# A change to a kernel

A Trainium2 kernel in raw Bass. Each change is traced through the code before it is run; then its result is given, and at the end why.

## The inputs

From the reference program:

~~~python
kernel_name = 'mk_xattn_ffn_d1_seqx_r4_ab06d1'
~~~

The reference program's inputs, by name, type and shape:

~~~text
x: float32 [4, 1024, 256]
ctx_1024: float32 [4, 64, 256]
mask_Bx1xSxS2_ik1: int32 [4, 1, 1024, 64]
L0_xattn_Wq: float32 [256, 256]
L0_xattn_bq: float32 [256]
L0_xattn_Wk: float32 [256, 16]
L0_xattn_bk: float32 [16]
L0_xattn_Wv: float32 [256, 16]
L0_xattn_bv: float32 [16]
L0_xattn_Wo: float32 [256, 256]
L0_xattn_bo: float32 [256]
L0_ffn_mix_kernel: float32 [3, 256]
L0_ffn_W1: float32 [9, 256, 64]
L0_ffn_b1: float32 [9, 64]
L0_ffn_W2: float32 [9, 64, 256]
L0_ffn_b2: float32 [9, 256]
L0_ffn_Wo1: float32 [256, 64]
L0_ffn_bo1: float32 [64]
L0_ffn_Wo2: float32 [64, 9]
L0_ffn_bo2: float32 [9]
L0_ffn_gamma: float32 [256]
L0_ffn_beta: float32 [256]
~~~

## The kernel

This version passes the check below. Parts that the changes do not touch are left out, as marked.

~~~python
from contextlib import ExitStack
import numpy as np
import concourse.bass as bass
from concourse import mybir
F32 = mybir.dt.float32
F32R = mybir.dt.float32r
BF16 = mybir.dt.bfloat16
I32 = mybir.dt.int32
ALU = mybir.AluOpType
ACT = mybir.ActivationFunctionType
AX = mybir.AxisListType
P = 128
B, S, D = 4, 1024, 256
SK = 64
H, DK = 16, 16
NPATH, DM = 9, 64
CH = 512
NJ = S // CH
# ... lines 19 to 28 left out
C_MI = C_D2 + 2 * SK
C_SM = C_MI + CH // 2
# ... lines 31 to 62 left out
def layer_program(nc, x, ctx, mask, Wq, bq, Wk, bk, Wv, bv, Wo, bo, mixk, W1, b1, W2, b2,
                  Wo1, bo1, Wo2, bo2, gamma, beta, consts, out):
    with ExitStack() as stack:
# ... lines 66 to 92 left out
        kst, ksth, kstl = sb("kst", [P, 2 * SK]), sb("ksth", [P, 2 * SK], F32R), sb("kstl", [P, 2 * SK], F32R)
# ... lines 94 to 100 left out
        mT = sb("mT", [P, NJ, CH], BF16)
# ... lines 102 to 107 left out
        qr, ql = sb("qr", [P, KD, CH], F32R), sb("ql", [P, KD, CH], F32R)
        mx = sb("mx", [P, NT, H])
        nm = sb("nm", [P, NT, 4, 2 * H], BF16)
        nmT = sb("nmT", [P, CH], BF16)
# ... lines 112 to 140 left out
        ps = stack.enter_context(nc.psum_tensor("ps", [P, 8, CH], F32))
        ident = cst[:, C_ID:C_ID + P]
        ident_b = cst[:, C_IB:C_IB + P // 2].bitcast(BF16)
        mask_ident = cst[:, C_MI:C_MI + CH // 2].bitcast(BF16)
        max_rows = cst[:, C_SM:C_SM + 2 * SK].bitcast(BF16)
        def bf16_bank(bank):
            return ps[:, bank, 0:CH // 2].bitcast(BF16)
        s_ident, s_rows, s_cst = sem("identity_loaded"), sem("score_constants_loaded"), sem("other_constants_loaded")
        s_ctx, s_wk, s_wq = sem("context_loaded"), sem("key_value_weights_loaded"), sem("wq_loaded")
        s_bq = sem("bq_loaded")
        s_wo_in, s_wf = sem("wo_loaded"), sem("ffn_weights_loaded")
        s_x = [sem(f"x_loaded{j}") for j in range(NJ)]
        s_m = [sem(f"mask_loaded{j}") for j in range(NJ)]
        s_bc32, s_bcr = sem("spread_constants_loaded"), sem("spread_constants_rounded")
        s_init = sem("memsets_done")
        s_wqh, s_wql, s_w1h, s_w1l = sem("wq_hi"), sem("wq_lo"), sem("w1_hi"), sem("w1_lo")
        s_w2h, s_w2l, s_ones = sem("w2_hi"), sem("w2_lo"), sem("b2_selector_ones")
        s_setup_pe, s_setup_v = sem("setup_products"), sem("setup_copies")
        s_km = sem("score_operands_built")
        s_ln1s, s_ln1p = sem("ln1_stats"), sem("ln1_mean_and_var")
        s_ln1v, s_ln1r, s_ln1b, s_ln1 = sem("ln1_var"), sem("ln1_rstd"), sem("ln1_bias"), sem("ln1_done")
        s_ln2s, s_ln2p = sem("ln2_stats"), sem("ln2_mean_and_var")
        s_ln2v, s_ln2r, s_ln2b, s_ln2 = sem("ln2_var"), sem("ln2_rstd"), sem("ln2_bias"), sem("ln2_done")
        s_ln3s, s_ln3p = sem("ln3_stats"), sem("ln3_mean_and_var")
        s_ln3v, s_ln3r, s_ln3 = sem("ln3_var"), sem("ln3_rstd"), sem("ln3_done")
        s_ln1d = sem("first_ln1_upper_tiles")
        s_mb, s_xb = sem("mask_bias"), sem("x_plus_bo")
        s_mTp, s_mT = sem("maskT_in_psum"), sem("maskT_copied")
        s_xTp, s_xTh, s_xTl = sem("xT_in_psum"), sem("xT_hi"), sem("xT_lo")
        s_qp, s_q, s_qr, s_ql = sem("q_in_psum"), sem("q_copied"), sem("q_rounded"), sem("q_remainder")
        s_kr = sem("keys_rounded_and_whole")
        s_sn, s_mx = sem("scores_for_max"), sem("max_taken")
        s_nmh, s_nm = sem("negmax_hi"), sem("negmax_split")
        s_nTp, s_nT = sem("negmaxT_in_psum"), sem("negmaxT_copied")
        s_st, s_e = sem("scoresT_in_psum"), sem("exp_done")
        s_o, s_dn, s_osb = sem("pv_in_psum"), sem("denominators_in_psum"), sem("pv_copied")
        s_inv, s_invh = sem("denominators_inverted"), sem("inverse_rounded")
        s_rd, s_bc, s_oT = sem("inverse_split"), sem("inverse_spread"), sem("attn_normalised")
        s_wo, s_x1 = sem("wo_in_psum"), sem("x1_done")
        s_x2p, s_x2T = sem("x2T_in_psum"), sem("x2T_copied")
        s_early1, s_early2, s_early, s_earlyh = sem("early_one_term"), sem("early_two_terms"), sem("early_mixed"), sem("early_hi")
        s_earlyl, s_edge = sem("early_lo"), sem("last_column_products")
        s_mix1, s_mix2, s_xm = sem("mix_one_term"), sem("mix_two_terms"), sem("mixed")
        s_xmh, s_xml = sem("mixed_hi"), sem("mixed_lo")
        s_f, s_fa, s_fv = sem("ffn_slot_filled"), sem("ffn_slot_read_by_act"), sem("ffn_slot_read_by_dve")
        s_th = sem("tanh_taken")
        s_gsum, s_gmax, s_gcand, s_oh = sem("gate_sum"), sem("gate_max"), sem("gate_cand"), sem("onehot")
        s_x1b, s_yg, s_yo = sem("x1_plus_beta"), sem("times_gamma"), sem("out_ready")
        s_lf, s_lfa, s_lfv = sem("last_ffn_filled"), sem("last_ffn_read_by_act"), sem("last_ffn_read_by_dve")
        s_lhh, s_lhl, s_lones = sem("last_selected_hi"), sem("last_selected_lo"), sem("last_b2_selector_ones")
        s_lyg, s_lx1b, s_lyo = sem("last_times_gamma"), sem("last_x1_plus_beta"), sem("last_out_ready")
        s_tb, s_tn, s_tg, s_ty = sem("tail_bias"), sem("tail_normalised"), sem("tail_times_gamma"), sem("tail_out_ready")
        s_xh2f, s_hh, s_hl = sem("xh2_kept"), sem("selected_hi"), sem("selected_lo")
        s_out = [sem(f"out_stored{j}") for j in range(NJ)]
        def at(b, per_row, n):
            return b * per_row + n
        xr = x.rearrange("b (j k p) d -> p b j k d", p=P, k=NT)
# ... lines 198 to 203 stand in the diff
            return slice(64 * a, 64 * a + 64)
        def banks_for_max(n, f):
            return (6, 2) if n and not f else (2, 4)
        def row_broadcast(vec, n, parts=P):
            return vec.rearrange("(o n) -> o n", o=1).broadcast_to([parts, n])
        HALVES = ((0, 1), (2, 3))
        LAST_GROUPS = ((0, 1), (2,), (3,))
        BEFORE_TAIL = NJ * (B - 1)
        TAIL_LN = (ln3, ln2)
        NFA, NFV, NU = NM, NM + 3, 2 * NM + 3
        class Path:
            def __init__(self, filled, read_by_act, read_by_dve, hi_done, lo_done):
                self.s_f, self.s_fa, self.s_fv, self.s_hh, self.s_hl = filled, read_by_act, read_by_dve, hi_done, lo_done
            def filled(self, b, j, use):
                return self.count(b, j, NU, self.uses.index(use) + 1)
            def read_by_act(self, b, j, n):
                return self.count(b, j, NFA, n)
            def read_by_dve(self, b, j, n):
                return self.first + self.count(b, j, NFV, n)
        class Usual(Path):
            uses = ["h0", "h4", "h1", "gate", "rep0", "h2", "h3", "rep1", "rep2", "rep3", "rep4", "w2a", "w2b"]
            by_act = [u in ("h4", "h0", "h1", "h2", "h3") for u in uses]
            w2 = HALVES
            first = 1
            def count(self, b, j, per, n):
                return at(b, NJ * per, j * per + n)
            def bank(self, j, use):
                return 6 + (j * NU + self.uses.index(use)) % 2
            def h(self, m, rows=slice(0, P)):
                return hs[rows, m, :]
            def selected(self, m, r):
                return hs[0:r, m, :] if m < 4 else h4s[0:r, :]
            def hi(self, m, r):
                return hmh[0:r, m, :]
            def lo(self, m, r):
                return hml[0:r, m, :]
            def x(self, k):
                return xh2f[:, k, :]
        class BehindSteps(Usual):
            uses = ["h0", "h4", "h1", "gate", "h2", "h3", "rep0", "rep1", "rep2", "rep3", "rep4", "w2a", "w2b"]
            by_act = [u in ("h4", "h0", "h1", "h2", "h3") for u in uses]
        class Last(Path):
            uses = ["h4", "h0", "h1", "gate", "h2", "h3", "rep0", "rep1", "rep2", "rep3", "rep4", "w2a", "w2b", "w2c"]
            banks = {"h4": 4, "h0": 0, "h1": 1, "h2": 2, "h3": 3, "gate": 5, "rep0": 0, "rep1": 1, "rep2": 2, "rep3": 3,
                     "rep4": 4, "w2a": 5, "w2b": 0, "w2c": 1}
            w2 = LAST_GROUPS
            first = 0
            def count(self, b, j, per, n):
                return n
            def bank(self, j, use):
                return self.banks[use]
            def h(self, m, rows=slice(0, P)):
                return e[rows, m, :]
            def selected(self, m, r):
                return e[0:r, m, :] if m < 4 else e[0:r, 5, :]
            def hi(self, m, r):
                return lhh[0:r, m, :] if m < 4 else xTh[0:r, 0, :]
            def lo(self, m, r):
                return qr[0:r, m, :] if m < KD else lhl[0:r, m - KD, :] if m < 4 else xTl[0:r, 0, :]
            def x(self, k):
                group = [k in tiles for tiles in self.w2].index(True)
                i = self.w2[group].index(k)
                return ps[:, self.banks[("w2a", "w2b", "w2c")[group]], i * D:(i + 1) * D]
# ... lines 267 to 273 left out
        def _(sp):
# ... lines 275 to 323 left out
            for half in range(2):
                h = slice(2 * half, 2 * half + 2)
                sp.wait_ge(s_ty, half + 1)
                sp.dma_start(outr[:, B - 1, 0, h], y[:, h, :]).then_inc(s_out[0], 16)
                sp.wait_ge(s_lyo, half + 1)
# ... lines 329 to 332 left out
        def _(pe):
# ... lines 334 to 380 left out
                pe.wait_ge(s_q, at(b, NJ * KD, j * KD))
                pe.wait_ge(s_qr, at(b, NJ, j))
                for c in range(KD):
                    if bank == 0:
                        pe.wait_ge(s_x2T, at(b, NJ * KD, (j - 2) * KD + c + 1))
                    for k in range(NT):
                        mm = nc.tensor.transpose(ps[:, bank + c, k * P:(k + 1) * P], xh1[:, k, c * P:(c + 1) * P], ident)
                    mm.then_inc(s_xTp, 1)
                if first:
                    mask_transposed(b, j, mask_bank)
            def wq(b, j, bank, first_f=False):
                pe.wait_ge(s_xTl, at(b, NJ, j + 1))
                if first_f:
                    pe.wait_ge(s_x1, at(b, 2 * NJ, 2 * j - 2))
                elif bank == 0:
                    pe.wait_ge(s_x2T, at(b, NJ * KD, (j - 1) * KD))
                for m in range(KD):
                    ms = slice(m * P, (m + 1) * P)
                    two_pass(ps[:, bank + m, :], (lambda k: wqh[:, k, ms], lambda k: wql[:, k, ms]), lambda k: xTh[:, k, :])
                    third_pass(ps[:, bank + m, :], lambda k: wqh[:, k, ms], lambda k: xTl[:, k, :]).then_inc(s_qp, 1)
            def scores_for_max(b, j, k, banks):
                if k == 0:
                    pe.wait_ge(s_qr, at(b, NJ, j + 1))
                    pe.wait_ge(s_km, at(b, 3, 1))
                    pe.wait_ge(s_mT, at(b, NJ, j + 1))
                if banks[k % 2] == 2 and k < 2:
                    pe.wait_ge(s_rd, at(b, NJ, j))
                if banks[k % 2] == 4 and k < 2:
                    pe.wait_ge(s_oT, at(b, 2 * NJ, 2 * j))
                if banks[k % 2] == 6 and k < 2:
                    pe.wait_ge(s_q, at(b, NJ * KD, (j + 1) * KD))
                if k >= 2:
                    pe.wait_ge(s_mx, at(b, NJ * NT, j * NT + k - 1))
                ks = slice(k * P, (k + 1) * P)
                bank = banks[k % 2]
                for a in range(2):
                    r = half_rows(a)
                    nc.tensor.matmul(ps[:, bank + a, :], mT[r, j, ks], mask_ident[r, :], start=True, stop=False)
                for m in range(KD):
                    for a in range(2):
                        r = half_rows(a)
                        mm = nc.tensor.matmul(ps[:, bank + a, m * 256:(m + 1) * 256], qr[r, m, ks], kmx[r, :],
                                              start=False, stop=(m == KD - 1))
                mm.then_inc(s_sn, 1)
            def negmax_transposed(b, j, bank, n):
                pe.wait_ge(s_nm, at(b, NJ, j + 1))
                if n:
                    pe.wait_ge(s_q, at(b, NJ * KD, (j + 1) * KD))
                for k in range(NT):
                    mm = nc.tensor.transpose(bf16_bank(bank)[:, k * P:(k + 1) * P], nm[:, k, :, :], ident_b)
                mm.then_inc(s_nTp, 1)
            def scores_transposed(b, j, t, front):
                if t == 0:
                    if front:
                        pe.wait_ge(s_mT, at(b, NJ, j + 2))
                    else:
                        pe.wait_ge(s_nT, at(b, NJ, j + 1))
# ... lines 438 to 459 stand in the diff
                if front and f:
                    pe.wait_ge(s_q, at(b, NJ * KD, (j + 2) * KD))
                else:
                    pe.wait_ge(s_x2T, at(b, NJ * KD, j * KD))
                for half in range(2):
                    pe.wait_ge(s_e, at(b, NJ * 4, j * 4 + 2 * half + 2))
                    for p in range(4):
                        mm = nc.tensor.matmul(ps[32 * p:32 * p + 32, half, :], vd[:, :], e[:, 4 * half + p, :],
                                              start=True, stop=True)
                mm.then_inc(s_o, 1)
                for p in range(NPAIR):
                    for k in range(NT):
                        mm = nc.tensor.matmul(ps[32 * k:32 * k + 32, 2, 0:P], cst[:, C_E + 32 * p:C_E + 32 * p + 32],
                                              e[:, p, k * P:(k + 1) * P], start=(p == 0), stop=(p == NPAIR - 1))
                mm.then_inc(s_dn, 1)
            def spread(b, j):
                pe.wait_ge(s_rd, at(b, NJ, j + 1))
                pe.wait_ge(s_osb, at(b, NJ, j + 1))
                for c in range(KD):
                    for k in range(NT):
                        mm = nc.tensor.matmul(ps[:, SPREAD_BANKS[k], c * P:(c + 1) * P], bc[quarter(k), c, :],
                                              rDs[quarter(k), :], start=True, stop=True)
                mm.then_inc(s_bc, 1)
            def project_out(b, j, tiles):
                pe.wait_ge(s_oT, at(b, 2 * NJ, 2 * j + tiles[0] // 2 + 1))
                for k in tiles:
                    for c in range(KD):
                        mm = nc.tensor.matmul(ps[:, k // 2, (k % 2) * D:(k % 2 + 1) * D], osb[:, c, k * P:(k + 1) * P],
                                              wo[:, c, :], start=(c == 0), stop=(c == KD - 1))
                mm.then_inc(s_wo, 1)
            def t2(b, j, bank=0):
                pe.wait_ge(s_x1, at(b, 2 * NJ, 2 * (j + 1)))
                pe.wait_ge(s_ln2, at(b, NJ, j + 1))
                for c in range(KD):
                    for k in range(NT):
                        mm = nc.tensor.transpose(ps[:, bank + c, k * P:(k + 1) * P], xh2[:, j, k, c * P:(c + 1) * P], ident)
                    mm.then_inc(s_x2p, 1)
            def take_slot(b, j, use, L):
                if L is last:
                    if use == "h4":
                        pe.wait_ge(s_x2T, at(b, NJ * KD, NJ * KD))
                        pe.wait_ge(s_oT, at(b, 2 * NJ, 2 * NJ))
                    elif use[:3] == "rep":
                        pe.wait_ge(L.s_fa, min(int(use[3]) + 2, NFA))
                    elif use == "w2a":
                        pe.wait_ge(L.s_fv, 1)
                    elif use == "w2b":
                        pe.wait_ge(L.s_fv, 2)
                    elif use == "w2c":
                        pe.wait_ge(L.s_fv, 3)
                else:
                    before = j * NU + L.uses.index(use) - 2
                    if before < 0:
                        pe.wait_ge(L.s_fv, L.read_by_dve(b, 0, before + 1))
                    else:
                        act = L.by_act[before % NU]
                        reads = sum(L.by_act[i % NU] == act for i in range(before + 1))
# ... lines 517 to 535 left out
            def rep(b, j, m, L=usual):
                o = take_slot(b, j, f"rep{m}", L)
                if m == 0:
                    pe.wait_ge(s_oh, at(b, NJ, j + 1))
                for k in range(NT):
                    ks = slice(k * P, (k + 1) * P)
                    for a in range(2):
                        p = 2 * m + a
                        if p < NPATH:
                            sel = oh[:, k, p:p + 1].broadcast_to([P, DM])
                            mm = nc.tensor.matmul(o[a * DM:(a + 1) * DM, ks], sel, ident_b, start=True, stop=True)
                        else:
                            mm = nc.tensor.matmul(o[DM:, ks], oh[:, k, :], ident_b,
                                                  start=True, stop=True)
                mm.then_inc(L.s_f, 1)
            def w2_product(b, j, k, terms, L=usual):
                group = [k in tiles for tiles in L.w2].index(True)
                use, i = ("w2a", "w2b", "w2c")[group], L.w2[group].index(k)
                if i == 0 and terms == "hi":
                    take_slot(b, j, use, L)
                o = ps[:, L.bank(j, use), i * D:(i + 1) * D]
                ks = slice(k * P, (k + 1) * P)
                for m in range(NM):
                    r = rows_of(m)
                    if terms == "hi":
                        if k == 0:
                            pe.wait_ge(L.s_hh, L.count(b, j, NM, m + 1))
                        nc.tensor.matmul(o, L.hi(m, r)[:, ks], w2h[0:r, m, :], start=(m == 0), stop=False)
                        nc.tensor.matmul(o, L.hi(m, r)[:, ks], w2l[0:r, m, :], start=False, stop=False)
                    else:
                        if k == 0:
                            pe.wait_ge(L.s_hl, L.first + L.count(b, j, NM, m + 1))
                        mm = nc.tensor.matmul(o, L.lo(m, r)[:, ks], w2h[0:r, m, :], start=False, stop=(m == NM - 1))
                if k == L.w2[group][-1] and terms == "lo":
                    mm.then_inc(L.s_f, 1)
            def w2_tiles(b, j, tiles, L=usual):
                for k in tiles:
                    w2_product(b, j, k, "hi", L)
                    w2_product(b, j, k, "lo", L)
            def step(n, front, f, after, late=None):
                banks = banks_for_max(n, f)
                fb = 0 if f else 6
                if n:
                    scores_transposed(*n, 0, front)
                if late:
                    wq(*front, fb, f)
                    t2(*late, 6 if f else 0)
                    scores_transposed(*n, 1, front)
                if f:
                    w1(*f, 0)
                    w1(*f, 4)
                if n and not late:
                    scores_transposed(*n, 1, front)
                if front and not late and n != (0, 0):
                    wq(*front, fb)
                if not n:
                    values()
                if f:
                    w1(*f, 1)
                    gate(*f)
                if n:
                    pv(*n, front, f)
                if f:
                    rep(*f, 0)
                    w1(*f, 2)
                    w1(*f, 3)
                elif front:
                    scores_for_max(*front, 0, banks)
                    scores_for_max(*front, 1, banks)
                if not n:
                    t1(*after, 6, 1)
                if n:
# ... lines 608 to 617 stand in the diff
                    scores_for_max(*front, 3, banks)
                if not n:
                    wq(*after, fb)
                if n:
# ... lines 622 to 633 stand in the diff
                    w2_product(*f, 2, "hi")
                    w2_product(*f, 0, "lo")
                    w2_tiles(*f, (1,))
                    w2_product(*f, 2, "lo")
                if f and front:
                    w2_tiles(*f, (3,))
                if front:
                    negmax_transposed(*front, 3 if f else 6 if n else 0, n)
                if after and n and not f:
                    t1(*after, 6)
                if f:
                    t2(*n)
                if f and not front:
                    w2_tiles(*f, (3,))
                if after and f:
                    t1(*after, 0)
            context_transposed()
            t1(0, 0, 6)
            keys()
            pe.wait_ge(s_wqh, 1)
            pe.wait_ge(s_wql, 1)
            pe.wait_ge(s_rows, 16)
            step(None, (0, 0), None, (0, 1))
            pe.wait_ge(s_cst, 16)
            pe.wait_ge(s_bcr, 1)
            pe.wait_ge(s_wo_in, 32)
            step((0, 0), (0, 1), None, (1, 0))
            step((0, 1), (1, 0), None, (1, 1), (0, 0))
            for done in (s_w1h, s_w1l, s_w2h, s_w2l):
                pe.wait_ge(done, 1)
            for r in range(1, B - 1):
                step((r, 0), (r, 1), (r - 1, 0), (r + 1, 0), (0, 1) if r == 1 else None)
                step((r, 1), (r + 1, 0), (r - 1, 1), (r + 1, 1))
            step((B - 1, 0), (B - 1, 1), (B - 2, 0), None)
            step((B - 1, 1), None, (B - 2, 1), None)
            f0, f1 = (B - 1, 0), (B - 1, 1)
            w1(*f0, 0, behind)
            w1(*f0, 4, behind)
            w1(*f0, 1, behind)
            gate(*f0, behind)
            w1(*f0, 2, behind)
            w1(*f0, 3, behind)
            rep(*f0, 0, behind)
            rep(*f0, 1, behind)
            w1(*f1, 4, last)
            rep(*f0, 2, behind)
            w1(*f1, 0, last)
            rep(*f0, 3, behind)
            w1(*f1, 1, last)
            rep(*f0, 4, behind)
            gate(*f1, last)
            w1(*f1, 2, last)
            w1(*f1, 3, last)
            for m in range(NM):
                rep(*f1, m, last)
            w2_tiles(*f0, range(NT), behind)
            w2_tiles(*f1, range(NT), last)
        @block.scalar
        def _(act):
            def load(dst, src, s):
                act.dma_start(dst, src).then_inc(s, 16)
            load(ctx_in, ctx.rearrange("b s d -> s b d"), s_ctx)
            load(wq32, Wq.rearrange("(c p) n -> p c n", p=P), s_wq)
            load(wk[:, :, :], Wk.rearrange("(c p) n -> p c n", p=P), s_wk)
            load(wv[:, :, :], Wv.rearrange("(c p) n -> p c n", p=P), s_wk)
            load(bks[:, :], bk.rearrange("(h p o) -> h p o", h=1, o=1).broadcast_to([P // DK, DK, 1]), s_wk)
            load(bvs[:, :], row_broadcast(bv, DK), s_wk)
            load(bqs[:, :], bq.rearrange("(c p) -> p c", p=P), s_bq)
            def wq_high():
                act.wait_ge(s_wq, 16)
                nc.scalar.activation(wqh[:, :, :], wq32, ACT.Copy).then_inc(s_wqh, 1)
            def split_ffn_weights():
                act.wait_ge(s_wf, 16 * WF_LOADS)
                nc.scalar.activation(w1h[:, :, :], w1_32, ACT.Copy).then_inc(s_w1h, 1)
                nc.scalar.activation(w2h[:, 0:4, :], w2_32[:, 0:4, :], ACT.Copy)
                r = DM + NPATH
                nc.scalar.activation(w2h[0:r, 4, :], w2_32[0:r, 4, :], ACT.Copy).then_inc(s_w2h, 1)
            def mask_copy(b, j, mask_bank):
                act.wait_ge(s_mTp, at(b, NJ, j + 1))
                nc.scalar.activation(mT[:, j, :], bf16_bank(mask_bank), ACT.Copy).then_inc(s_mT, 1)
            def copies_t1(b, j, bank, first=False, mask_bank=2):
                if not first:
                    act.wait_ge(s_st, at(b, NJ * NPAIR, (j - 1) * NPAIR))
                    mask_copy(b, j, mask_bank)
                act.wait_ge(s_qp, at(b, NJ * KD, j * KD))
                for c in range(KD):
                    act.wait_ge(s_xTp, at(b, NJ * KD, j * KD + c + 1))
                    nc.scalar.activation(xTh[:, c, :], ps[:, bank + c, :], ACT.Copy).then_inc(s_xTh, 1)
                if first:
                    mask_copy(b, j, mask_bank)
            def q_copy(b, j, bank):
                if (b, j) == (0, 0):
                    act.wait_ge(s_bq, 16)
                act.wait_ge(s_st, at(b, NJ * NPAIR, j * NPAIR))
                for m in range(KD):
                    act.wait_ge(s_qp, at(b, NJ * KD, j * KD + m + 1))
                    nc.scalar.activation(q[:, m, :], ps[:, bank + m, :], ACT.Identity, bias=bqs[:, m:m + 1]).then_inc(s_q, 1)
            def q_round(b, j):
                act.wait_ge(s_q, at(b, NJ * KD, (j + 1) * KD))
                nc.scalar.activation(qr[:, :, :], q[:, :, :], ACT.Copy).then_inc(s_qr, 1)
            def maxima(b, j, bank):
                act.wait_ge(s_nTp, at(b, NJ, j + 1))
                act.wait_ge(s_st, at(b, NJ * NPAIR, j * NPAIR))
                nc.scalar.activation(nmT[:, :], bf16_bank(bank), ACT.Copy).then_inc(s_nT, 1)
            def softmax_exp(b, j, half):
# ... lines 739 to 746 stand in the diff
                nc.scalar.activation(osb[:, :, :], ps[:, 0:2, :], ACT.Copy).then_inc(s_osb, 1)
            def copy_t2(b, j, bank=0):
                act.wait_ge(s_xm, at(b, NJ * KD, 0))
                for c in range(KD):
                    act.wait_ge(s_x2p, at(b, NJ * KD, j * KD + c + 1))
                    nc.scalar.activation(x2T[:, c, 1 + j * CH:1 + (j + 1) * CH], ps[:, bank + c, :], ACT.Copy).then_inc(s_x2T, 1)
            def layernorm1_apply(b, j):
                act.wait_ge(s_xTp, at(b, NJ * KD, j * KD))
                act.wait_ge(s_ln1b, at(b, NJ, j + 1))
                for k in range(NT // 2 if (b, j) == (0, 0) else NT):
                    a = nc.scalar.activation(xh1[:, k, :], xin[:, j, k, :], ACT.Identity,
                                             bias=ln1[5][:, k:k + 1], scale=ln1[7][:, k:k + 1])
                a.then_inc(s_ln1, 1)
            def layernorm2_apply(b, j):
                act.wait_ge(s_ln2b, at(b, NJ, j + 1))
                for k in range(NT):
                    a = nc.scalar.activation(xh2[:, j, k, :], x1[:, j, k, :], ACT.Identity,
                                             bias=ln2[5][:, k:k + 1], scale=ln2[7][:, k:k + 1])
                a.then_inc(s_ln2, 1)
            def mixed_hi(b, j):
                for c in range(KD):
                    act.wait_ge(s_xm, at(b, NJ * KD, j * KD + c + 1))
                    nc.scalar.activation(xmh[:, c, j * CH:(j + 1) * CH], xm[:, c, :], ACT.Copy).then_inc(s_xmh, 1)
            def early_mixed_hi(b):
                for c in range(KD):
                    act.wait_ge(s_early, at(b, KD, c + 1))
                    nc.scalar.activation(xmh[:, c, 0:CH - 1], xm[:, c, 0:CH - 1], ACT.Copy).then_inc(s_earlyh, 1)
            def hidden(b, j, m, L=usual):
                act.wait_ge(L.s_f, L.filled(b, j, f"h{m}"))
                bank = L.bank(j, f"h{m}")
                if L is not last and m == 0:
                    act.wait_ge(s_hl, 1 + at(b, NJ * NM, j * NM))
                if m == 4:
                    if L is last:
                        act.wait_ge(s_dn, at(b, NJ, NJ))
                        act.wait_ge(s_f, usual.filled(b, 0, "gate"))
                    nc.scalar.activation(thT[DM:, :], ps[DM:, bank, :], ACT.Tanh, bias=b1s[DM:, 4:5]).then_inc(s_th, 1)
                    nc.scalar.activation(L.h(4, slice(0, DM)), ps[0:DM, bank, :], ACT.Identity,
                                         bias=b1s[0:DM, 4:5]).then_inc(L.s_fa, 1)
                else:
                    nc.scalar.activation(L.h(m), ps[:, bank, :], ACT.Identity, bias=b1s[:, m:m + 1]).then_inc(L.s_fa, 1)
            def keep_xh2(b, j):
                act.wait_ge(s_yg, 1 + at(b, NJ, j))
                nc.scalar.activation(xh2f[:, :, :], xh2[:, j], ACT.Copy).then_inc(s_xh2f, 1)
            def selected_hi(b, j, m, L=usual):
                act.wait_ge(L.s_fv, L.read_by_dve(b, j, m + 2))
                r = rows_of(m)
                nc.scalar.activation(L.hi(m, r), L.selected(m, r), ACT.Copy).then_inc(L.s_hh, 1)
            def step(n, front, f, after, late=None):
                if n:
                    softmax_exp(*n, 0)
                if late and f:
                    copy_t2(*late, 6)
                    softmax_exp(*n, 1)
                    q_copy(*front, 0)
                elif late:
# ... lines 803 to 850 left out
            nc.scalar.activation(tables[:, :], halfneg[:, :], ACT.Exp)
# ... lines 852 to 885 left out
            for i, half in enumerate(HALVES):
                act.wait_ge(s_tb, i + 1)
                for k in half:
# ... lines 889 to 892 left out
        def _(dve):
# ... lines 894 to 989 left out
            def q_round(b, j):
                for m in range(KD):
                    dve.wait_ge(s_q, at(b, NJ * KD, j * KD + m + 1))
                    a = v.tensor_copy(qr[:, m, :], q[:, m, :])
                a.then_inc(s_qr, 1)
            def take_max(b, j, k, banks):
                dve.wait_ge(s_sn, at(b, NJ * NT, j * NT + k + 1))
                bank = banks[k % 2]
                v.tensor_reduce(mx[:, k, :].rearrange("p (a h) -> p a h", a=2),
                                ps[:, bank:bank + 2, :].rearrange("p a (h s) -> p a h s", s=SK),
                                AX.X, ALU.max).then_inc(s_mx, 1)
# ... lines 1001 to 1015 left out
            def attn_normalise(b, j):
                dve.wait_ge(s_bc, at(b, NJ, j + 1))
                dve.wait_ge(s_osb, at(b, NJ, j + 1))
                for half in range(2):
                    h, banks = slice(2 * half * P, 2 * (half + 1) * P), slice(SPREAD_BANKS[2 * half], SPREAD_BANKS[2 * half] + 2)
                    o = osb[:, :, h].rearrange("p c (k t) -> p k c t", k=2)
                    v.tensor_tensor(o, o, ps[:, banks, 0:KD * P].rearrange("p k (c t) -> p k c t", c=KD),
                                    ALU.mult).then_inc(s_oT, 1)
            def x1_stats(b, j, half):
                c = at(b, NJ, j + 1)
                h = slice(2 * half, 2 * half + 2)
                dve.wait_ge(s_xb, c)
                dve.wait_ge(s_wo, at(b, 2 * NJ, 2 * j + half + 1))
                v.tensor_tensor(x1[:, j, h, :], ps[:, half, :].rearrange("p (k d) -> p k d", d=D), x1[:, j, h, :],
                                ALU.add).then_inc(s_x1, 1)
                dve.wait_ge(s_x1, at(b, 2 * NJ, 2 * j + half + 1))
                row_stats(lambda k: x1[:, j, k, :], ln2, (2 * half, 2 * half + 1)).then_inc(s_ln2s, 1)
                if half:
# ... lines 1034 to 1093 left out
            def select(b, j, m, L=usual):
                dve.wait_ge(L.s_fa, L.read_by_act(b, j, min(m + 2, NFA)))
                dve.wait_ge(L.s_f, L.filled(b, j, f"rep{m}"))
                r = rows_of(m)
                v.tensor_tensor(L.selected(m, r), L.h(m, slice(0, r)), ps[0:r, L.bank(j, f"rep{m}"), :],
# ... lines 1099 to 1113 left out
            def residual_row_stats(b, j, group, L=usual):
                dve.wait_ge(L.s_fv, L.read_by_dve(b, j, NFV - 1 + group))
                row_stats(L.x, TAIL_LN[L is last], L.w2[group]).then_inc(s_ln3s, 1)
            def residual_stats(b, j, half):
                c = at(b, NJ, j + 1)
                residual_row_stats(b, j, half)
                if half:
                    variance(ln3, (s_ln3s, s_ln3p, s_ln3v), c, 2 * c)
            def tail_variance(i, stats, sign=1.0):
                ln, tiles = TAIL_LN[i // 2], HALVES[i % 2]
                t = slice(tiles[0], tiles[-1] + 1)
                dve.wait_ge(s_ln3s, 2 * BEFORE_TAIL + stats)
                for k in tiles:
                    a = v.bn_aggr(ln[1][:, k, 0:2], ln[0][:, k].rearrange("p a c -> p (a c)"))
                a.then_inc(s_ln3p, 1)
                dve.wait_ge(s_ln3p, BEFORE_TAIL + i + 1)
                v.tensor_scalar(ln[3][:, t], ln[1][:, t, 0], sign, None, ALU.mult)
                v.tensor_scalar(ln[6][:, t], ln[1][:, t, 1], EPS, None, ALU.add).then_inc(s_ln3v, 1)
            def layernorm3_apply(b, j):
                c = at(b, NJ, j + 1)
                normalise(lambda k: xh2f[:, k, :], lambda k: xh2f[:, k, :], ln3, s_ln3r, s_ln3, c)
            def step(n, front, f, after, late=None):
                banks = banks_for_max(n, f)
                if after:
                    layernorm1_stats(*after)
                if n and n == (0, 0):
                    ffn_weights_lo()
                if late and f:
                    last_column(late[0])
                elif late:
                    dve.wait_ge(s_wf, 16 * WF_LOADS)
                    early_mix(late[0])
                if f and f[1] == 0:
                    second_mix(f[0])
                if f and n[1] == NJ - 1:
                    early_mix(n[0])
                if front and not f:
                    q_round(*front)
                if not n:
                    values()
                if f:
                    argmax(*f)
                    select(*f, 0)
                if n:
                    invert(*n)
                if front and not f:
                    take_max(*front, 0, banks)
                    take_max(*front, 1, banks)
                if not n:
                    x_lo(*after, 6)
                if n:
                    attn_normalise(*n)
                if f:
                    select(*f, 1)
                    select(*f, 2)
                    if front:
                        take_max(*front, 0, banks)
# ... lines 1171 to 1182 stand in the diff
                    if front:
                        take_max(*front, 2, banks)
                        take_max(*front, 3, banks)
                        split_max(*front)
                    if n:
                        x1_stats(*n, 0)
                        x1_stats(*n, 1)
                if f:
                    residual(*f, 0)
                    residual_stats(*f, 0)
                if f and not front:
                    last_column(n[0])
                if f:
                    residual(*f, 1)
                    residual_stats(*f, 1)
                if f and front and n[1] == NJ - 1:
                    last_column(n[0])
                if n and not front:
                    second_mix(n[0])
                if after and n:
                    x_lo(*after, 0 if f else 6)
                if f and front:
                    layernorm3_apply(*f)
                elif n and front:
                    layernorm2_apply(*n)
            layernorm1_stats(0, 0)
            transposed_context_copied()
            first_layernorm1_upper()
            memsets()
            key_weights_repeated()
            wq_lo()
            x_lo(0, 0, 6)
            keys()
            step(None, (0, 0), None, (0, 1))
            step((0, 0), (0, 1), None, (1, 0))
            step((0, 1), (1, 0), None, (1, 1), (0, 0))
            for r in range(1, B - 1):
                step((r, 0), (r, 1), (r - 1, 0), (r + 1, 0), (0, 1) if r == 1 else None)
                step((r, 1), (r + 1, 0), (r - 1, 1), (r + 1, 1))
            step((B - 1, 0), (B - 1, 1), (B - 2, 0), None)
            step((B - 1, 1), None, (B - 2, 1), None)
            f0, f1 = (B - 1, 0), (B - 1, 1)
            argmax(*f0, behind)
            layernorm3_apply(B - 2, 1)
            mixed_lo(*f1)
            for m in range(NM):
                select(*f0, m, behind)
            v.memset(e[DM:, 4, :], 1.0).then_inc(s_lones, 1)
            argmax(*f1, last)
            dve.wait_ge(s_lones, 1)
            for m in range(NM):
                select(*f1, m, last)
            for m in range(NM):
                last_selected_lo(*f1, m)
            for half in range(2):
                residual(*f0, half, behind)
                residual_row_stats(*f0, half, behind)
                tail_variance(half, half + 1, -1.0)
# ... lines 1241 to 1253 left out
        def _(pool):
# ... lines 1255 to 1260 left out
            def operands(b):
# ... lines 1262 to 1264 left out
                for keys in (kst, ksth):
# ... lines 1266 to 1268 left out
                g.tensor_tensor(kstl[:, :], kst[:, :], ksth[:, :].bitcast(F32), ALU.subtract).then_inc(s_km, 1)
# ... lines 1270 to 1288 left out
            def q_lo(b, j):
                pool.wait_ge(s_qr, at(b, NJ, j + 1))
                for c in range(KD):
                    g.tensor_tensor(ql[:, c, :], q[:, c, :], qr[:, c, :].bitcast(F32), ALU.subtract).then_inc(s_ql, 1)
# ... lines 1293 to 1438 left out
~~~

## The check

Each version is built for the chip and then run in the instruction-level simulator with its race detector on. The run must end, and the outputs must be finite and agree with the reference within bounds. A version can fail by a data race, a semaphore race, a deadlock, NaN or inf, wrong values, a read of memory that it has not written, or a refusal by the build. The simulator fills memory that was never written with NaN and refuses most reads of bytes that still belong to an earlier tile.

## Change 1, to the kernel above

~~~diff
--- before.py
+++ after.py
@@ -198,6 +198,8 @@
         outr = out.rearrange("b (j k p) d -> p b j k d", p=P, k=NT)
         mr = mask.rearrange("b o (j k p) s -> p (b o) j k s", p=P, k=NT)
         SPREAD_BANKS = (0, 1, 4, 5)
+        PAIR_ORDER = (0, 2, 1, 3)
+        SCORE_BANK = [2 + PAIR_ORDER.index(g) for g in range(4)]
         def quarter(g):
             return slice(32 * g, 32 * g + 32)
         def half_rows(a):
@@ -438,22 +440,23 @@
                     pe.wait_ge(s_q, at(b, NJ * KD, (j + 1) * KD))
                     pe.wait_ge(s_km, at(b, 3, 2))
                     pe.wait_ge(s_mx, at(b, NJ * NT, (j + 1) * NT))
+                for g in PAIR_ORDER:
+                    if t and g < 2:
+                        pe.wait_ge(s_e, at(b, NJ * 4, j * 4 + g + 1))
+                    nc.tensor.matmul(ps[:, SCORE_BANK[g], :], ksth[quarter(g), :], qr[quarter(g), t, :], start=True, stop=False)
                 for g in range(4):
-                    if t and g % 2 == 0:
-                        pe.wait_ge(s_e, at(b, NJ * 4, j * 4 + g // 2 + 1))
-                    nc.tensor.matmul(ps[:, 2 + g, :], ksth[quarter(g), :], qr[quarter(g), t, :], start=True, stop=False)
-                for g in range(4):
-                    nc.tensor.matmul(ps[:, 2 + g, :], kstl[quarter(g), :], qr[quarter(g), t, :], start=False, stop=False)
+                    nc.tensor.matmul(ps[:, SCORE_BANK[g], :], kstl[quarter(g), :], qr[quarter(g), t, :], start=False, stop=False)
                 pe.wait_ge(s_ql, at(b, NJ * KD, j * KD + t + 1))
                 for g in range(4):
-                    nc.tensor.matmul(ps[:, 2 + g, :], ksth[quarter(g), :], ql[quarter(g), t, :], start=False, stop=False)
-                for g in (0, 2, 1, 3):
-                    r = half_rows(g // 2)
-                    nc.tensor.matmul(ps[:, 2 + g, :], mask_ident[r, 0:P], mT[r, j, :], start=False, stop=False)
+                    nc.tensor.matmul(ps[:, SCORE_BANK[g], :], ksth[quarter(g), :], ql[quarter(g), t, :], start=False, stop=False)
                 if t == 0:
                     pe.wait_ge(s_nT, at(b, NJ, j + 1))
                 for g in range(4):
-                    nc.tensor.matmul(ps[:, 2 + g, :], max_rows[quarter(g), t * P:(t + 1) * P], nmT[quarter(g), :],
+                    nc.tensor.matmul(ps[:, SCORE_BANK[g], :], max_rows[quarter(g), t * P:(t + 1) * P], nmT[quarter(g), :],
+                                     start=False, stop=False)
+                for g in PAIR_ORDER:
+                    r = half_rows(g // 2)
+                    nc.tensor.matmul(ps[:, SCORE_BANK[g], :], mask_ident[r, 0:P], mT[r, j, :],
                                      start=False, stop=True).then_inc(s_st, 1)
             def pv(b, j, front, f):
                 pe.wait_ge(s_km, at(b, 3, 3))
@@ -608,10 +611,9 @@
                     spread(*n)
                 if f:
                     rep(*f, 1)
+                    rep(*f, 2)
                     if front:
                         scores_for_max(*front, 0, banks)
-                    rep(*f, 2)
-                    if front:
                         scores_for_max(*front, 1, banks)
                 elif front:
                     scores_for_max(*front, 2, banks)
@@ -622,12 +624,11 @@
                     project_out(*n, (0, 1))
                 if f:
                     rep(*f, 3)
-                    if front:
-                        scores_for_max(*front, 2, banks)
                     rep(*f, 4)
                 if n:
                     project_out(*n, (2, 3))
                 if f and front:
+                    scores_for_max(*front, 2, banks)
                     scores_for_max(*front, 3, banks)
                 if f:
                     w2_product(*f, 0, "hi")
@@ -739,8 +740,9 @@
                 act.wait_ge(s_dn, at(b, NJ, j))
                 for i in (2 * half, 2 * half + 1):
                     act.wait_ge(s_st, at(b, NJ * NPAIR, j * NPAIR + 2 * i + 2))
-                    bank = 2 + 2 * (i % 2)
-                    nc.scalar.activation(e[:, 2 * i:2 * i + 2, :], ps[:, bank:bank + 2, :], ACT.Exp).then_inc(s_e, 1)
+                    g = i % 2
+                    nc.scalar.activation(e[:, 4 * half + g:4 * half + g + 3:2, :], ps[:, 2 + 2 * g:4 + 2 * g, :],
+                                         ACT.Exp).then_inc(s_e, 1)
             def pv_copy(b, j):
                 act.wait_ge(s_o, at(b, NJ, j + 1))
                 act.wait_ge(s_wo, at(b, 2 * NJ, 2 * j))
@@ -1171,12 +1173,11 @@
                         take_max(*front, 1, banks)
                     select(*f, 3)
                     select(*f, 4)
-                    if front:
-                        take_max(*front, 2, banks)
                     if n:
                         x1_stats(*n, 0)
                         x1_stats(*n, 1)
                     if front:
+                        take_max(*front, 2, banks)
                         take_max(*front, 3, banks)
                         split_max(*front)
                 else:
~~~

### Trace

1. The hunks, in order.
- Hunk 1 adds `PAIR_ORDER = (0, 2, 1, 3)` and `SCORE_BANK`.
- Hunk 2, `scores_transposed` on TensorE: quarter g goes to bank `SCORE_BANK[g]`. The `s_e` waits are re-indexed. The mask matmuls move last and take over `stop=True` and the `s_st` increment.
- Hunk 3, TensorE `step`: `rep(*f, 2)` moves ahead of `scores_for_max(*front, 0, banks)`.
- Hunk 4, TensorE `step`: `scores_for_max(*front, 2, banks)` moves behind `rep(*f, 4)` and `project_out(*n, (2, 3))`.
- Hunk 5, `softmax_exp` on ScalarE: the destination in `e` becomes a slice of step 2.
- Hunk 6, VectorE `step`: `take_max(*front, 2, banks)` moves behind both `x1_stats`.

2. Banks. `PAIR_ORDER.index(g)` is 0, 2, 1, 3 for g = 0..3, so `SCORE_BANK` = [2, 4, 3, 5]. Each row tile `quarter(g)` keeps a bank of its own, and the set is still 2 to 5. The mask matmuls in order 0, 2, 1, 3 use rows 0:64, 64:128, 0:64, 64:128 into banks 2, 3, 4, 5. Every bank is opened by one `start=True` matmul and closed by its mask matmul, one group per bank.

3. Does each exp wait for the banks it reads? `softmax_exp` waits for `2 * i + 2`, up to 8 per chunk, so NPAIR is 8: four increments for each of t = 0, 1. For chunk (0,0), t = 0: count 1 closes bank 2 (quarter 0), count 2 bank 3 (quarter 2), count 3 bank 4 (quarter 1), count 4 bank 5 (quarter 3).
- i = 0 waits `s_st` ≥ 2 and reads `ps[:, 2:4]`.
- i = 1 waits ≥ 4 and reads `ps[:, 4:6]`.
- i = 2 and 3 wait ≥ 6 and ≥ 8 for the same banks at t = 1.
The Trainium skill, "TensorE: Matmul & The Clock Gate", states that matmuls start and end in program order, so count 2 covers every earlier write to banks 2 and 3. The two matmuls still to come write banks 4 and 5, which i = 0 does not touch. The last chunk (3,1) has base 3·16 + 8 = 56 and waits for 58, 60, 62, 64, the final total.

4. Does `e` keep its layout? Before, quarter g of half t landed in `e[:, 4t + g]`. Now, with half 0 and g = 0, the slice is `0:3:2` = {0, 2}, fed by banks 2, 3 = quarters 0, 2. With g = 1 it is `1:4:2` = {1, 3}, fed by banks 4, 5 = quarters 1, 3. Half 1 gives `4:7:2` = {4, 6} and `5:8:2` = {5, 7}. The largest stop is 8, and `e[:, 4 * half + p, :]` in `pv` already reaches index 7. Both sides are two rows of 512. The step of 2 moves along the free dimension only, and ScalarE reading PSUM and writing SBUF is legal. `pv` waits `s_e` ≥ `j * 4 + 2 * half + 2`, which covers both activations of a half, so all four slices are written before they are read.

5. Overwrite at t = 1. In order 0, 2, 1, 3: g = 0 waits `s_e` ≥ base + 1 (exp i = 0, reader of banks 2, 3) and writes bank 2. g = 2 follows behind that wait into bank 3. g = 1 waits base + 2 (reader of banks 4, 5) and writes bank 4, then g = 3 writes bank 5. The old waits were base + 1 and base + 2 as well, so none was lost. The waits in the first `if t == 0` block are unchanged and precede the first write.

6. Other readers of `s_st`. On ScalarE, `q_copy` and `maxima` wait for `j * NPAIR`, and `copies_t1` for `(j - 1) * NPAIR`: whole chunks only. The last reads of `nmT`, `qr` and `ql` now come before the mask matmuls that carry the count, and the mask matmuls read `mT` themselves, so a full count still covers every operand. The sum per bank has the same five terms, with mask and negative maximum swapped. That alters fp32 rounding only: an unmasked score is still near zero at the end and a masked one strongly negative. The value of the mask bias stands in left-out lines.

7. Do hunks 3, 4 and 6 form a cycle? In steps with f and front, `banks` is (2, 4).
TensorE order: spread, rep1, rep2, max-scores 0, 1, project_out (0,1), rep3, rep4, project_out (2,3), max-scores 2, 3, w2.
VectorE order: attn_normalise, select 1, 2, take_max 0, 1, select 3, 4, x1_stats 0, 1, take_max 2, 3, split_max, residual.
- rep2 takes a slot two uses back; in `Usual.uses` that is "h3", read by ScalarE. rep1 waits on "h2". Neither depends on a maximum.
- max-scores 0 needs `s_rd` from `invert`, and max-scores 1 needs `s_oT` ≥ `2 * j` of front, both halves of `attn_normalise(*n)`. Both come before select 1 on VectorE.
- rep3 and rep4 wait for the VectorE reads of rep1 and rep2, which are select 1 and 2.
- select 3, 4 need rep3, rep4 and `s_fa`; x1_stats need `s_wo`. All of these precede max-scores 2 on TensorE.
- max-scores 2 and 3 wait `s_mx` ≥ base + 1 and base + 2, from take_max 0 and 1.
- take_max 2 waits `s_sn` ≥ base + 3, which needs nothing from x1_stats.
- The w2 slots wait for select 3 and 4, which now stand ahead of take_max 2.
Every wait points backwards in both orders. ScalarE's `step` is mostly left out; of the waits of max-scores, `s_qr` and `s_mT` come from it, and both moves on TensorE make those waits later, never earlier.

8. Bank clashes from the moves. Max-scores 2 writes banks 2, 3 after take_max 0 has read them; max-scores 3 writes banks 4, 5 after take_max 1. Meanwhile x1_stats reads banks 0, 1 and the selects read banks 6, 7. `negmax_transposed` into bank 3 waits `s_nm`, after `split_max`. The Trainium skill, "PSUM — Partial Sum Buffer", warns that different row tiles must not write one bank together. In max-scores half a goes to `bank + a`, and its new neighbours write banks 1, 6 or 7. The next `scores_transposed` still waits `s_mx` ≥ `(j + 1) * NT`.

9. Counts. `s_sn`, `s_mx`, `s_f`, `s_wo`, `s_e` and `s_st` each keep one incrementing engine, the same totals and, by bank, the same order within each counter. The moved `take_max` writes `mx[:, 2]` and stays before `split_max`. No allocation grows.

10. No fault follows from the printed lines. The riskiest new access is the exp of `ps[:, 2:4]` while TensorE finishes banks 4 and 5, with its strided write into `e`. It is closed by `act.wait_ge(s_st, ... 2 * i + 2)` together with the mask matmuls running in `PAIR_ORDER`, and the rewrite at t = 1 by `pe.wait_ge(s_e, ... g + 1)`. The remaining doubt lies in the left-out ScalarE order and in rounding. The version is expected to pass.

Verdict before the run: it passes the check (chance of passing: 87 in 100).

### Result

The version passed the check. It also gave the right result on a Trainium2 chip.

## Why change 1 passed

A near version failed with a data race:

~~~text
PsumBankConflict: PSUM bank conflict (core 0): PE WRITE(ps) and the earlier PE WRITE(ps) both use PSUM bank 2, partitions 0-31, and nothing orders them: the earlier instruction is PE instruction #107 and engine PE is only synchronized with PE instructions through #78. PSUM collision: two Tensor Engine matmuls from different row tiles (stationary operands at SBUF partitions 0 and 32, tiling mode 32x128) write the same PSUM bank quadrant (partitions 0-127 and 0-127) without ordering. The PE array runs different row tiles of one tiling mode concurrently; on trn2 this is NRT error 1004 (PSUM_COLLISION) at 4 or more fp32 columns per matmul and silently wrong sums at 1-2 columns.
[cut]
~~~

From that version to this one (the hunks that bear on the fault; one other is left out):

~~~diff
--- before.py
+++ after.py
@@ -199,4 +199,6 @@
         mr = mask.rearrange("b o (j k p) s -> p (b o) j k s", p=P, k=NT)
         SPREAD_BANKS = (0, 1, 4, 5)
+        PAIR_ORDER = (0, 2, 1, 3)
+        SCORE_BANK = [2 + PAIR_ORDER.index(g) for g in range(4)]
         def quarter(g):
             return slice(32 * g, 32 * g + 32)
@@ -439,21 +441,21 @@
                     pe.wait_ge(s_km, at(b, 3, 2))
                     pe.wait_ge(s_mx, at(b, NJ * NT, (j + 1) * NT))
+                for g in PAIR_ORDER:
+                    if t and g < 2:
+                        pe.wait_ge(s_e, at(b, NJ * 4, j * 4 + g + 1))
+                    nc.tensor.matmul(ps[:, SCORE_BANK[g], :], ksth[quarter(g), :], qr[quarter(g), t, :], start=True, stop=False)
                 for g in range(4):
-                    if t and g % 2 == 0:
-                        pe.wait_ge(s_e, at(b, NJ * 4, j * 4 + g // 2 + 1))
-                    nc.tensor.matmul(ps[:, 2 + g, :], ksth[quarter(g), :], qr[quarter(g), t, :], start=True, stop=False)
-                for g in range(4):
-                    nc.tensor.matmul(ps[:, 2 + g, :], kstl[quarter(g), :], qr[quarter(g), t, :], start=False, stop=False)
+                    nc.tensor.matmul(ps[:, SCORE_BANK[g], :], kstl[quarter(g), :], qr[quarter(g), t, :], start=False, stop=False)
                 pe.wait_ge(s_ql, at(b, NJ * KD, j * KD + t + 1))
                 for g in range(4):
-                    nc.tensor.matmul(ps[:, 2 + g, :], ksth[quarter(g), :], ql[quarter(g), t, :], start=False, stop=False)
-                for other in range(2):
-                    for g in range(4):
-                        r = quarter(g ^ other)
-                        nc.tensor.matmul(ps[:, 2 + g, :], mask_ident[r, 0:P], mT[r, j, :], start=False, stop=False)
+                    nc.tensor.matmul(ps[:, SCORE_BANK[g], :], ksth[quarter(g), :], ql[quarter(g), t, :], start=False, stop=False)
                 if t == 0:
                     pe.wait_ge(s_nT, at(b, NJ, j + 1))
                 for g in range(4):
-                    nc.tensor.matmul(ps[:, 2 + g, :], max_rows[quarter(g), t * P:(t + 1) * P], nmT[quarter(g), :],
+                    nc.tensor.matmul(ps[:, SCORE_BANK[g], :], max_rows[quarter(g), t * P:(t + 1) * P], nmT[quarter(g), :],
+                                     start=False, stop=False)
+                for g in PAIR_ORDER:
+                    r = half_rows(g // 2)
+                    nc.tensor.matmul(ps[:, SCORE_BANK[g], :], mask_ident[r, 0:P], mT[r, j, :],
                                      start=False, stop=True).then_inc(s_st, 1)
             def pv(b, j, front, f):
~~~

The weak place is the mask term in `scores_transposed`. The Trainium skill, "PSUM — Partial Sum Buffer", states that two TensorE writes from different row tiles of one tiling mode into one bank and quadrant collide, and the message gives the same rule.

The near version split the mask with `r = quarter(g ^ other)`. For g = 0, bank 2 was written from `quarter(0)` and then from `quarter(1)`, both 32-row tiles, with no wait between them. That matches "SBUF partitions 0 and 32, tiling mode 32x128". Of the printed matmuls, only the mask matmul with `other` = 1 and g = 0 writes bank 2 from a 32-row tile at partition 32.

This version, like the kernel before the change, uses one matmul per bank with `r = half_rows(g // 2)`. With `SCORE_BANK` = [2, 4, 3, 5], each bank sees one 32-row tile and one 64-row tile within `scores_transposed`:
- bank 2: quarter 0, rows 0:64
- bank 3: quarter 2, rows 64:128
- bank 4: quarter 1, rows 0:64
- bank 5: quarter 3, rows 64:128

In banks 4 and 5 the start partitions differ (32 and 0, 96 and 64), but the tile heights differ too, so the rule does not apply. The mask matmuls run in `PAIR_ORDER` and carry `s_st`, so count 2 closes banks 2 and 3, and count 4 closes banks 4 and 5. The chip run gave the right result.

The trace in hindsight. One clause of step 7 is false: the `s_qr` and `s_mT` waits stand under `if k == 0`, so only hunk 3 makes them later, and hunk 4 moves max-scores 2, which has neither. The conclusion of that step still holds. Steps 2, 3 and 5 decided it: one quarter per bank, and `s_st` and `s_e` counts that match the banks.

Step 2 listed the mask rows but did not test them against the row-tile rule; step 8 applied that rule to `scores_for_max` alone. Banks 4 and 5, written from starts 32 and 0, and 96 and 64, went unexamined.

Step 3 inferred NPAIR = 8, which is not printed. Step 6 rested on the unprinted mask bias. Step 7 rested on the left-out ScalarE `step` for "Neither depends on a maximum", and on partly left-out `take_slot` lines. The result settles the doubts about ScalarE order and rounding for these inputs.

To carry over. When a change remaps PSUM banks or re-slices the rows of matmuls that accumulate into one bank, list for each bank the start partition and row count of every stationary operand. Two different row tiles of one tiling mode (rows and columns both, as in the message's 32x128) must not write one bank and quadrant without a wait or an explicit drain between them.
